# A change to a kernel

A Trainium2 kernel in raw Bass. Each change is traced through the code before it is run; then its result is given, and at the end why.

## The inputs

From the reference program:

~~~python
kernel_name = 'mk_dlrm_tower_d1_rec_r8_8edde9'
~~~

The reference program's inputs, by name, type and shape:

~~~text
r_bottom_mlp_out: float32 [2048, 128]
ids: int32 [2048, 27]
tbl_0: float32 [1250, 128]
tbl_1: float32 [125000, 128]
tbl_2: float32 [12500, 128]
tbl_3: float32 [1000, 128]
tbl_4: float32 [1000, 128]
tbl_5: float32 [12500, 128]
tbl_6: float32 [1250, 128]
tbl_7: float32 [12500, 128]
tbl_8: float32 [12500, 128]
tbl_9: float32 [1000, 128]
tbl_10: float32 [1250, 128]
tbl_11: float32 [1000, 128]
tbl_12: float32 [1250, 128]
tbl_13: float32 [1250, 128]
tbl_14: float32 [12500, 128]
tbl_15: float32 [12500, 128]
tbl_16: float32 [1250, 128]
tbl_17: float32 [1000, 128]
tbl_18: float32 [1000, 128]
tbl_19: float32 [1000, 128]
tbl_20: float32 [1000, 128]
tbl_21: float32 [12500, 128]
tbl_22: float32 [1000, 128]
tbl_23: float32 [1250, 128]
tbl_24: float32 [1000, 128]
tbl_25: float32 [1250, 128]
tbl_26: float32 [1250, 128]
W_top1: float32 [607, 512]
b_top1: float32 [512]
W_top2: float32 [512, 256]
b_top2: float32 [256]
W_top3: float32 [256, 1]
~~~

## The kernel

This version passes the check below.

~~~python
import concourse.bass as bass
from concourse import mybir
from contextlib import ExitStack
BATCH = 2048
DIM = 128
FEATURES = 27
ROWS = [1250, 125000, 12500, 1000, 1000, 12500, 1250, 12500, 12500, 1000, 1250, 1000, 1250, 1250,
        12500, 12500, 1250, 1000, 1000, 1000, 1000, 12500, 1000, 1250, 1000, 1250, 1250]
HIDDEN1, HIDDEN2 = 512, 256
STEP = 256
STEPS = BATCH // STEP
TILES = STEP // 128
NP = 8
PICK_ROWS, PICK_PART = 1000, 125
PICK_CHUNKS = PICK_ROWS // PICK_PART
PICKED = [f for f in range(FEATURES) if ROWS[f] == PICK_ROWS][:NP]
GATHERED = [f for f in range(FEATURES) if f not in PICKED]
SLOTS = GATHERED + PICKED
NG = len(GATHERED)
HALVES = 2
PASSES = [(0, 0), (1, 0), (0, 1)]
SLOT_PAD = 32
QUADS = 4
PROD_ROWS = (QUADS - 1) * SLOT_PAD + FEATURES
GROUPS = 128 // QUADS
GROUPS_PER_USE = 8
USES = GROUPS // GROUPS_PER_USE
COLS = TILES * GROUPS
SHIFTS = FEATURES // 2
WRAP = FEATURES + SHIFTS
CHUNKS = 3
SHIFTS_PER_CHUNK = 4
CUT = FEATURES // CHUNKS
PAIRS_PER_CHUNK = SHIFTS_PER_CHUNK * FEATURES + CUT
KC1 = 1 + CHUNKS
NC1, NC2 = HIDDEN1 // 128, HIDDEN2 // 128
TURN_WIDTH = 4
TURNS = -(-NG // TURN_WIDTH)
STAGES = 4
PICKS = [("pick", n, None) for n in range(NP)]
TURN = [[("turn", t * TURNS + n) for n in range(TURNS)] for t in range(TILES)]
PROD = [[("prod", t * USES + u) for u in range(USES)] for t in range(TILES)]
ALL = None
def mlp(tile):
    return ([("h1", n, tile) for n in range(NC1)], [("h2", n, tile) for n in range(NC2)], [("y", 0, tile)])
H1, H2, Y = mlp(ALL)
MLP = H1 + H2 + Y
def woven(a, b, lead):
    out, a, b = a[:lead], list(a[lead:]), list(b)
    while a or b:
        out = out + b[:1] + a[:1]
        a, b = a[1:], b[1:]
    return out
(H1_A, H2_A, Y_A), (H1_B, H2_B, Y_B) = mlp(0), mlp(1)
LAST_MLP = H1_A + H2_A + H1_B[:1] + Y_A + H1_B[1:] + H2_B + Y_B
OPENING, INNER, CLOSING, AFTER = "opening", "inner", "closing", "after"
ORDER = {
    OPENING: (woven(PICKS, TURN[0] + TURN[1][:1], 2) + TURN[1][1:2] + PROD[0][:2] + TURN[1][2:3] + PROD[0][2:]
              + TURN[1][3:] + PROD[1]),
    INNER: (woven(PICKS, TURN[0] + TURN[1][:1], 1) + TURN[1][1:2] + PROD[0] + woven(H1[:3], TURN[1][2:], 1) + H1[3:]
            + PROD[1][:1] + H2 + PROD[1][1:2] + Y + PROD[1][2:]),
    CLOSING: (woven(PICKS, TURN[0] + TURN[1][:1], 1) + TURN[1][1:2] + PROD[0] + TURN[1][2:] + H1[:1]
              + PROD[1] + H1[1:] + H2 + Y),
    AFTER: LAST_MLP,
}
SHARED = ("pick", "h1", "h2", "y")
def turn_width(q):
    return min(TURN_WIDTH, NG - TURN_WIDTH * (q % TURNS))
def shared_place(kind, item):
    return [x for x in ORDER[kind] if x[0] in SHARED].index(item)
def pair_rows():
    def row(i, k):
        a, b = SLOTS[i], SLOTS[(i + k) % FEATURES]
        hi, lo = max(a, b), min(a, b)
        return DIM + hi * (hi - 1) // 2 + lo
    rows = []
    for c in range(CHUNKS):
        for k in range(SHIFTS_PER_CHUNK * c + 1, SHIFTS_PER_CHUNK * (c + 1) + 1):
            rows += [row(i, k) for i in range(FEATURES)]
        rows += [row(i, SHIFTS) for i in range(CUT * c, CUT * (c + 1))]
    return rows
def build(nc, gather_ids, pick_ids, bottom_t, tables, w_bottom, w_pairs, b1, w2, b2, w3, out):
    fp32, f32r, i32 = mybir.dt.float32, mybir.dt.float32r, mybir.dt.int32
    ALU, ACT = mybir.AluOpType, mybir.ActivationFunctionType
    ctx = ExitStack()
    with ctx:
        def sb(name, shape, dt):
            return ctx.enter_context(nc.sbuf_tensor(name, shape, dt))
        def pb(name, shape, dt):
            return ctx.enter_context(nc.psum_tensor(name, shape, dt))
        def sem(name):
            return ctx.enter_context(nc.semaphore(name))
        gids_all = sb("gids_all", [128, STEPS, TILES * NG], i32)
        gids = [sb(f"gids{p}", [128, TILES * NG], i32) for p in range(2)]
        rows = sb("rows", [128, 2, TILES, NG * DIM], fp32)
        features = sb("features", [128, TILES, GROUPS, QUADS, SLOT_PAD], fp32)
        pids = sb("pids", [128, NP, STEP], i32)
        onehot = sb("onehot", [128, 2, PICK_CHUNKS, STEP], f32r)
        halves = sb("halves", [128, NP, HALVES, PICK_CHUNKS * DIM], f32r)
        products = sb("products", [128, FEATURES, COLS], fp32)
        x1 = sb("x1", [128, KC1, STEP], fp32)
        x1_half = [sb(f"x1_half{h}", [128, KC1, STEP], f32r) for h in range(HALVES)]
        w1_half = [sb(f"w1_half{h}", [128, KC1, HIDDEN1], f32r) for h in range(HALVES)]
        w2_sb = sb("w2_sb", [128, NC1, HIDDEN2], fp32)
        w3_sb = sb("w3_sb", [128, NC2], fp32)
        b1_sb = sb("b1_sb", [128, NC1], fp32)
        b2_sb = sb("b2_sb", [128, NC2], fp32)
        hid1 = sb("hid1", [128, NC1, STEP], fp32)
        hid2 = sb("hid2", [128, NC2, STEP], fp32)
        y_sb = sb("y_sb", [1, STEP], fp32)
        ident = sb("ident", [128, 128], fp32)
        row_id_i = sb("row_id_i", [128, PICK_CHUNKS], i32)
        row_id = sb("row_id", [128, PICK_CHUNKS], fp32)
        table_size = PICK_CHUNKS * DIM
        staged = [rows[0:PICK_PART, 1, n // 2, n % 2 * table_size:(n % 2 + 1) * table_size] for n in range(STAGES)]
        w1_staged = [hid1[:, n * HIDDEN1 // STEP:(n + 1) * HIDDEN1 // STEP, :].rearrange("p a b -> p (a b)")
                     for n in range(2)]
        turned = [pb(f"turned{n}", [128, TURN_WIDTH, 128], fp32) for n in range(2)]
        prods = [pb(f"prods{n}", [128, GROUPS_PER_USE, 128], fp32) for n in range(2)]
        shared = [pb(f"shared{n}", [128, 512], fp32) for n in range(2)]
        scratch = nc.dram_tensor("scratch", (128, WRAP, COLS), fp32, kind="Internal").ap()
        gids_loaded = sem("gids_loaded")
        gids_copied = sem("gids_copied")
        carried = sem("carried")
        pids_loaded = sem("pids_loaded")
        bottom_loaded = sem("bottom_loaded")
        table_loaded = [sem(f"table_loaded{n}") for n in range(STAGES)]
        weights_loaded = sem("weights_loaded")
        w1_loaded = [sem(f"w1_loaded{n}") for n in range(2)]
        w1_added = sem("w1_added")
        w1_split = sem("w1_split")
        w1_high = sem("w1_high")
        x1_high = sem("x1_high")
        x1_split = sem("x1_split")
        ident_zero = sem("ident_zero")
        ident_ready = sem("ident_ready")
        iota_ready = sem("iota_ready")
        consts_ready = sem("consts_ready")
        padded = sem("padded")
        high_ready = sem("high_ready")
        low_ready = sem("low_ready")
        gathered = [[sem(f"gathered{p}{q}") for q in range(TILES * TURNS)] for p in range(2)]
        onehot_ready = sem("onehot_ready")
        shared_full = sem("shared_full")
        shared_free = sem("shared_free")
        turned_full = sem("turned_full")
        turned_free = sem("turned_free")
        prods_full = sem("prods_full")
        prods_free = sem("prods_free")
        scratch_written = sem("scratch_written")
        pairs_loaded = sem("pairs_loaded")
        last_pairs_loaded = sem("last_pairs_loaded")
        y_stored = sem("y_stored")
        def of_tile(cols, tile):
            if tile is ALL:
                return cols
            return cols.rearrange("d (g t m) -> d g t m", g=QUADS, t=TILES)[:, :, tile, :]
        PAIR_LOADS = CHUNKS * (SHIFTS_PER_CHUNK + 1)
        WEIGHT_LOADS = 4
        def first(s):
            return type(s) is int and s == 0
        def shared_before(s):
            return 0 if first(s) else s * (NP + len(MLP)) - len(MLP)
        def shared_bank(s, par, place):
            return shared[place % 2 if first(s) else (par * (NP + len(MLP)) + len(MLP) + place) % 2]
        def run_steps(engine, body):
            body(0, 0, OPENING)
            with engine.Fori(0, (STEPS - 2) // 2) as i:
                body(i * 2 + 1, 1, INNER)
                body(i * 2 + 2, 0, INNER)
            body(STEPS - 1, 1, CLOSING)
        block = ctx.enter_context(nc.Block())
        @block.gpsimd
        def _(pool):
            nc.gpsimd.memset(ident[:, :], 0.0).then_inc(ident_zero, 1)
            nc.gpsimd.iota(row_id_i[:, :], pattern=[[1, PICK_CHUNKS]], base=0,
                           channel_multiplier=PICK_CHUNKS).then_inc(iota_ready, 1)
            pool.wait_ge(ident_zero, 1)
            nc.gpsimd.affine_select(out=ident[:, :], in_=ident[:, :], compare_op=ALU.not_equal, fill=1.0,
                                    base=0, pattern=[[-1, 128]], channel_multiplier=1).then_inc(ident_ready, 1)
            pool.wait_ge(gids_loaded, 16)
            nc.gpsimd.tensor_copy(gids[0][:, :], gids_all[:, 0, :]).then_inc(gids_copied, 1)
            def step(s, par, k, last=False):
                pool.wait_ge(gids_copied, s + 1)
                pool.sem_inc(carried, 1)
                for t in range(TILES):
                    if not k_is_0(k):
                        pool.wait_ge(turned_full, (s - 2) * (TILES * TURNS) + (t + 1) * TURNS)
                        pool.sem_inc(carried, 1)
                    elif par == 1:
                        pool.wait_ge(low_ready, NP)
                    for g, f in enumerate(GATHERED):
                        pool.indirect_dma_start(
                            rows[:, par, t, g * DIM:(g + 1) * DIM], None, tables[f][:, :],
                            bass.IndirectOffsetOnAxis(ap=gids[par][:, t * NG + g:t * NG + g + 1], axis=0),
                        ).then_inc(gathered[par][t * TURNS + g // TURN_WIDTH], 16)
                    if t == 0 and not last:
                        if not (k_is_0(k) and par == 0):
                            for q in range(TILES * TURNS):
                                pool.wait_ge(gathered[1 - par][q], 16 * turn_width(q) * (k + par))
                            pool.sem_inc(carried, 1)
                        nc.gpsimd.tensor_copy(gids[1 - par][:, :], gids_all[:, s + 1, :]).then_inc(gids_copied, 1)
            def k_is_0(k):
                return type(k) is int and k == 0
            step(0, 0, 0)
            step(1, 1, 0)
            with pool.Fori(1, STEPS // 2 - 1) as i:
                step(i * 2, 0, i)
                step(i * 2 + 1, 1, i)
            step(STEPS - 2, 0, STEPS // 2 - 1)
            step(STEPS - 1, 1, STEPS // 2 - 1, last=True)
        @block.sync
        def _(sp):
            def load_pids(s):
                sp.dma_start(pids[:, :, :], pick_ids[s, :, :].partition_broadcast(128)).then_inc(pids_loaded, 16)
            def load_bottom(s):
                sp.dma_start(x1[:, 0, :], bottom_t[s, :, :]).then_inc(bottom_loaded, 16)
            def store_y(s):
                sp.dma_start(out[s, :, :], y_sb[:, :]).then_inc(y_stored, 16)
            def finish_y(s, kind):
                sp.wait_ge(shared_free, shared_before(s) + shared_place(kind, Y[0]) + 1)
                store_y(s - 1)
                sp.wait_ge(y_stored, s * 16)
            sp.dma_start(gids_all[:, :, :], gather_ids[:, :, :]).then_inc(gids_loaded, 16)
            load_pids(0)
            for n, f in enumerate(PICKED):
                if n >= STAGES:
                    sp.wait_ge(low_ready, n - STAGES + 1)
                sp.dma_start(staged[n % STAGES], tables[f].rearrange("(p c) d -> p (c d)", p=PICK_PART)
                             ).then_inc(table_loaded[n % STAGES], 16)
            sp.dma_start(w1_staged[0], w_bottom[0, :, :]).then_inc(w1_loaded[0], 16)
            sp.dma_start(w1_staged[1], w_bottom[1, :, :]).then_inc(w1_loaded[1], 16)
            for c in range(CHUNKS):
                if c == 0:
                    sp.wait_ge(w1_added, 1)
                else:
                    sp.wait_ge(w1_split, c)
                sp.dma_start(w1_staged[(c + 1) % 2][0:PAIRS_PER_CHUNK, :], w_pairs[c, :, :]
                             ).then_inc(w1_loaded[(c + 1) % 2], 16)
            def relayout(s, tiles=range(TILES), loaded=pairs_loaded):
                t0, n_tiles = tiles[0], len(tiles)
                cols = slice(t0 * GROUPS, (t0 + n_tiles) * GROUPS)
                sp.wait_ge(prods_free, s * (TILES * USES) + (t0 + n_tiles) * USES)
                sp.dma_start(scratch[:, 0:FEATURES, cols], products[:, :, cols]).then_inc(scratch_written, 16)
                sp.dma_start(scratch[:, FEATURES:WRAP, cols], products[:, 0:SHIFTS, cols]).then_inc(scratch_written, 16)
                sp.wait_ge(scratch_written, s * 32 + 32 * (t0 + 1))
                by_quad = scratch.rearrange("(g i) j m -> g (i j m)", g=QUADS)
                one_on = (WRAP + 1) * COLS
                def diagonal(c, part, shift, i0, n):
                    start = i0 * one_on + shift * COLS
                    src = by_quad[:, start:start + n * one_on].rearrange("g (i x) -> i g x", i=n)[:, :, cols]
                    dst = x1[part:part + n, 1 + c, :].rearrange("q (g m) -> q g m", g=QUADS)[:, :, cols]
                    sp.dma_start(dst, src).then_inc(loaded, 16)
                for c in range(CHUNKS):
                    for r in range(SHIFTS_PER_CHUNK):
                        diagonal(c, r * FEATURES, SHIFTS_PER_CHUNK * c + r + 1, 0, FEATURES)
                    diagonal(c, SHIFTS_PER_CHUNK * FEATURES, SHIFTS, CUT * c, CUT)
            def step(s, par, kind):
                if kind != CLOSING:
                    sp.wait_ge(onehot_ready, s * NP + NP)
                    load_pids(s + 1)
                if kind == INNER:
                    finish_y(s, kind)
                elif kind == CLOSING:
                    sp.wait_ge(x1_split, s)
                load_bottom(s)
                if kind != CLOSING:
                    relayout(s)
                else:
                    relayout(s, [0])
                    relayout(s, [1], last_pairs_loaded)
                    finish_y(s, kind)
            run_steps(sp, step)
            sp.wait_ge(shared_free, shared_before(STEPS) + len(LAST_MLP))
            store_y(STEPS - 1)
            sp.wait_ge(y_stored, 16 * STEPS)
        @block.scalar
        def _(act):
            def load_weights():
                act.dma_start(w2_sb[:, :, :], w2.rearrange("(c p) n -> p c n", p=128)).then_inc(weights_loaded, 16)
                act.dma_start(w3_sb[:, :], w3[:, :]).then_inc(weights_loaded, 16)
                act.dma_start(b1_sb[:, :], b1[:, :]).then_inc(weights_loaded, 16)
                act.dma_start(b2_sb[:, :], b2[:, :]).then_inc(weights_loaded, 16)
            def high_half(n):
                act.wait_ge(table_loaded[n % STAGES], 16 * (n // STAGES + 1))
                nc.scalar.copy(halves[0:PICK_PART, n, 0, :], staged[n % STAGES]).then_inc(high_ready, 1)
            for n in range(STAGES):
                high_half(n)
                if n == 0:
                    load_weights()
            def copy_shared(s, par, kind, item):
                what, n, tile = item
                place = shared_place(kind, item)
                src = shared_bank(s, par, place)[:, 0:STEP if tile is ALL else 128]
                act.wait_ge(shared_full, shared_before(s) + place + 1)
                if item == H1[0]:
                    act.wait_ge(weights_loaded, 16 * WEIGHT_LOADS)
                    act.wait_ge(w1_split, KC1)
                if what == "pick":
                    ins = nc.scalar.copy(features[:, :, :, :, NG + n].rearrange("d t m g -> d g t m"),
                                         src.rearrange("d (g t m) -> d g t m", g=QUADS, t=TILES))
                elif what == "h1":
                    ins = nc.scalar.activation(of_tile(hid1[:, n, :], tile), src, ACT.Relu, bias=b1_sb[:, n:n + 1])
                elif what == "h2":
                    ins = nc.scalar.activation(of_tile(hid2[:, n, :], tile), src, ACT.Relu, bias=b2_sb[:, n:n + 1])
                else:
                    if kind == AFTER:
                        act.wait_ge(y_stored, 16 * (STEPS - 1))
                    ins = nc.scalar.copy(of_tile(y_sb[0:1, :], tile), src[0:1, :])
                ins.then_inc(shared_free, 1)
            def copy_turned(s, q):
                t, n = divmod(q, TURNS)
                act.wait_ge(turned_full, s * (TILES * TURNS) + q + 1)
                width = turn_width(q)
                dst = features[:, t, :, :, TURN_WIDTH * n:TURN_WIDTH * n + width].rearrange("d m g f -> d g m f")
                nc.scalar.copy(dst, turned[q % 2][:, 0:width, :].rearrange("d f (g m) -> d g m f", g=QUADS)
                               ).then_inc(turned_free, 1)
            def copy_products(s, q):
                t, u = divmod(q, USES)
                if q == 0 and first(s):
                    act.wait_ge(padded, 1)
                elif q == 0:
                    act.wait_ge(scratch_written, s * 32)
                act.wait_ge(prods_full, s * (TILES * USES) + q + 1)
                m0 = t * GROUPS + GROUPS_PER_USE * u
                for g in range(QUADS):
                    quad = slice(SLOT_PAD * g, min(SLOT_PAD * (g + 1), PROD_ROWS))
                    last = nc.scalar.copy(products[quad, :, m0:m0 + GROUPS_PER_USE].rearrange("p j m -> p m j"),
                                          prods[q % 2][quad, :, FEATURES * g:FEATURES * (g + 1)])
                last.then_inc(prods_free, 1)
            def step(s, par, kind):
                for item in ORDER[kind]:
                    if item[0] == "turn":
                        copy_turned(s, item[1])
                    elif item[0] == "prod":
                        copy_products(s, item[1])
                    else:
                        if kind == OPENING and item[1] + STAGES < NP:
                            high_half(item[1] + STAGES)
                        copy_shared(s, par, kind, item)
            run_steps(act, step)
            step(STEPS, 0, AFTER)
        @block.vector
        def _(dve):
            nc.vector.memset(features[:, :, :, :, FEATURES:SLOT_PAD], 0.0)
            nc.vector.memset(products[SLOT_PAD * (QUADS - 1):, :, :], 0.0).then_inc(padded, 1)
            dve.wait_ge(iota_ready, 1)
            nc.vector.tensor_copy(row_id[:, :], row_id_i[:, :]).then_inc(consts_ready, 1)
            dve.wait_ge(consts_ready, 1)
            def low_half(n):
                dve.wait_ge(high_ready, n + 1)
                nc.vector.tensor_tensor(halves[0:PICK_PART, n, 1, :], staged[n % STAGES],
                                        halves[0:PICK_PART, n, 0, :].bitcast(fp32),
                                        ALU.subtract).then_inc(low_ready, 1)
            def split_w1():
                for c in range(KC1):
                    used = slice(0, DIM if c == 0 else PAIRS_PER_CHUNK)
                    here = w1_staged[c % 2][used, :]
                    if c == 0:
                        for n in range(2):
                            dve.wait_ge(w1_loaded[n], 16)
                        nc.vector.tensor_tensor(here, here, w1_staged[1], ALU.add).then_inc(w1_added, 1)
                        dve.wait_ge(w1_added, 1)
                    else:
                        dve.wait_ge(w1_loaded[c % 2], 16 * (c // 2 + 1 + c % 2))
                    nc.vector.tensor_copy(w1_half[0][used, c, :], here).then_inc(w1_high, 1)
                    dve.wait_ge(w1_high, c + 1)
                    nc.vector.tensor_tensor(w1_half[1][used, c, :], here, w1_half[0][used, c, :].bitcast(fp32),
                                            ALU.subtract).then_inc(w1_split, 1)
            def split_x1(s, tile=ALL):
                if tile is not ALL:
                    dve.wait_ge(shared_full, shared_before(s) + shared_place(CLOSING, H1[-1]) + 1)
                dve.wait_ge(bottom_loaded, s * 16 + 16)
                if tile == 1:
                    dve.wait_ge(last_pairs_loaded, 16 * PAIR_LOADS)
                else:
                    dve.wait_ge(pairs_loaded, s * (16 * PAIR_LOADS) + 16 * PAIR_LOADS)
                splits = s + 1 if tile is ALL else s + 1 + tile
                blocks = [(slice(0, DIM), 0)] + [(slice(0, PAIRS_PER_CHUNK), 1 + c) for c in range(CHUNKS)]
                for used, c in blocks:
                    last = nc.vector.tensor_copy(of_tile(x1_half[0][used, c, :], tile), of_tile(x1[used, c, :], tile))
                last.then_inc(x1_high, 1)
                dve.wait_ge(x1_high, splits)
                for used, c in blocks:
                    last = nc.vector.tensor_tensor(of_tile(x1_half[1][used, c, :], tile), of_tile(x1[used, c, :], tile),
                                                   of_tile(x1_half[0][used, c, :], tile).bitcast(fp32), ALU.subtract)
                last.then_inc(x1_split, 1)
            def step(s, par, kind):
                dve.wait_ge(pids_loaded, s * 16 + 16)
                for n in range(NP):
                    if n >= 2:
                        if kind == OPENING:
                            low_half(n)
                        dve.wait_ge(shared_full, shared_before(s) + shared_place(kind, PICKS[n - 2]) + 1)
                    elif n == 0 and kind != OPENING:
                        dve.wait_ge(prods_full, (s - 1) * (TILES * USES) + 1)
                    for c in range(PICK_CHUNKS):
                        last = nc.vector.tensor_scalar(onehot[0:PICK_PART, (par * NP + n) % 2, c, :],
                                                       pids[0:PICK_PART, n, :],
                                                       row_id[0:PICK_PART, c:c + 1], None, ALU.is_equal)
                    last.then_inc(onehot_ready, 1)
                    if kind == OPENING and n == 1:
                        low_half(0)
                        low_half(1)
                if kind == OPENING:
                    split_w1()
                else:
                    split_x1(s - 1)
            run_steps(dve, step)
            for t in range(TILES):
                split_x1(STEPS - 1, t)
        @block.tensor
        def _(pe):
            pe.wait_ge(ident_ready, 1)
            def pick(s, par, n, dst):
                pe.wait_ge(onehot_ready, s * NP + n + 1)
                if first(s):
                    pe.wait_ge(low_ready, n + 1)
                for half in range(HALVES):
                    for c in range(PICK_CHUNKS):
                        last = nc.tensor.matmul(dst, halves[0:PICK_PART, n, half, c * DIM:(c + 1) * DIM],
                                                onehot[0:PICK_PART, (par * NP + n) % 2, c, :],
                                                start=(half == 0 and c == 0),
                                                stop=(half == HALVES - 1 and c == PICK_CHUNKS - 1))
                return last
            def layer1(s, n, tile, dst):
                cols = slice(128 * n, 128 * n + 128)
                if n == 0:
                    pe.wait_ge(w1_split, KC1)
                    pe.wait_ge(x1_split, s + (tile or 0))
                for c in range(KC1):
                    used = slice(0, DIM if c == 0 else PAIRS_PER_CHUNK)
                    for wh, xh in PASSES:
                        last = nc.tensor.matmul(dst, w1_half[wh][used, c, cols], of_tile(x1_half[xh][used, c, :], tile),
                                                start=(c == 0 and (wh, xh) == PASSES[0]),
                                                stop=(c == KC1 - 1 and (wh, xh) == PASSES[-1]))
                return last
            def layer2(n, tile, dst):
                for c in range(NC1):
                    last = nc.tensor.matmul(dst, w2_sb[:, c, 128 * n:128 * n + 128],
                                            of_tile(hid1[:, c, :], tile),
                                            start=(c == 0), stop=(c == NC1 - 1))
                return last
            def layer3(tile, dst):
                for c in range(NC2):
                    last = nc.tensor.matmul(dst, w3_sb[:, c:c + 1], of_tile(hid2[:, c, :], tile),
                                            start=(c == 0), stop=(c == NC2 - 1))
                return last
            def fill_shared(s, par, kind, item):
                what, n, tile = item
                place = shared_place(kind, item)
                dst = shared_bank(s, par, place)[:, 0:STEP if tile is ALL else 128]
                if not (first(s) and place < 2):
                    pe.wait_ge(shared_free, shared_before(s) + place - 1)
                if what == "pick":
                    last = pick(s, par, n, dst)
                elif what == "h1":
                    last = layer1(s, n, tile, dst)
                elif what == "h2":
                    pe.wait_ge(shared_free, shared_before(s) + shared_place(kind, mlp(tile)[0][-1]) + 1)
                    last = layer2(n, tile, dst)
                else:
                    pe.wait_ge(shared_free, shared_before(s) + shared_place(kind, mlp(tile)[1][-1]) + 1)
                    last = layer3(tile, dst[0:1, :])
                last.then_inc(shared_full, 1)
            def transpose_rows(s, par, q):
                t, n = divmod(q, TURNS)
                pe.wait_ge(gathered[par][q], (s - par) * (8 * turn_width(q)) + 16 * turn_width(q))
                if not (first(s) and q < 2):
                    pe.wait_ge(turned_free, s * (TILES * TURNS) + q - 1)
                for j in range(turn_width(q)):
                    g = TURN_WIDTH * n + j
                    last = nc.tensor.transpose(turned[q % 2][:, j, :], rows[:, par, t, g * DIM:(g + 1) * DIM],
                                               ident[:, :])
                last.then_inc(turned_full, 1)
            def pair_products(s, kind, q):
                t, u = divmod(q, USES)
                if u == 0:
                    pe.wait_ge(turned_free, s * (TILES * TURNS) + (t + 1) * TURNS)
                    if t == 0:
                        pe.wait_ge(shared_free, shared_before(s) + shared_place(kind, PICKS[-1]) + 1)
                if not (first(s) and q < 2):
                    pe.wait_ge(prods_free, s * (TILES * USES) + q - 1)
                for j in range(GROUPS_PER_USE):
                    group = features[:, t, GROUPS_PER_USE * u + j, :, :]
                    last = nc.tensor.matmul(prods[q % 2][0:PROD_ROWS, j, 0:QUADS * FEATURES], group.rearrange("d g f -> d (g f)")[:, 0:PROD_ROWS],
                                            group[:, :, 0:FEATURES], start=True, stop=True)
                last.then_inc(prods_full, 1)
            def step(s, par, kind):
                for item in ORDER[kind]:
                    if item[0] == "turn":
                        transpose_rows(s, par, item[1])
                    elif item[0] == "prod":
                        pair_products(s, kind, item[1])
                    else:
                        fill_shared(s, par, kind, item)
            run_steps(pe, step)
            step(STEPS, 0, AFTER)
def kernel(**inputs):
    import numpy as np
    import concourse.bacc as bacc
    from concourse.bass_utils import run_bass_kernel_spmd
    a = {name: np.asarray(x) for name, x in inputs.items()}
    ids, w1 = a["ids"], a["W_top1"]
    def in_product_order(x):
        return x.reshape(STEPS, TILES, QUADS, GROUPS, -1).transpose(0, 2, 1, 3, 4).reshape(STEPS, STEP, -1)
    laid = {
        "gather_ids": ids[:, GATHERED].reshape(STEPS, TILES, 128, NG).transpose(2, 0, 1, 3)
                      .reshape(128, STEPS, TILES * NG),
        "pick_ids": in_product_order(ids[:, PICKED]).transpose(0, 2, 1),
        "bottom_t": in_product_order(a["r_bottom_mlp_out"]).transpose(0, 2, 1),
        "w_bottom": np.stack([w1[:DIM], w1[-DIM:]]),
        "w_pairs": w1[pair_rows()].reshape(CHUNKS, PAIRS_PER_CHUNK, HIDDEN1),
        "b1": a["b_top1"].reshape(NC1, 128).T,
        "w2": a["W_top2"],
        "b2": a["b_top2"].reshape(NC2, 128).T,
        "w3": a["W_top3"].reshape(NC2, 128).T,
    }
    laid.update({f"tbl_{f}": a[f"tbl_{f}"] for f in range(FEATURES)})
    laid = {name: np.ascontiguousarray(x) for name, x in laid.items()}
    nc = bacc.Bacc("TRN2", target_bir_lowering=False, num_devices=1)
    ap = {name: nc.dram_tensor(f"in_{name}", x.shape, mybir.dt.from_np(x.dtype), kind="ExternalInput").ap()
          for name, x in laid.items()}
    out = nc.dram_tensor("out_y", (STEPS, 1, STEP), mybir.dt.float32, kind="ExternalOutput").ap()
    build(nc, ap["gather_ids"], ap["pick_ids"], ap["bottom_t"], [ap[f"tbl_{f}"] for f in range(FEATURES)],
          ap["w_bottom"], ap["w_pairs"], ap["b1"], ap["w2"], ap["b2"], ap["w3"], out)
    r = run_bass_kernel_spmd(nc, [{f"in_{name}": x for name, x in laid.items()}], core_ids=[0])
    y = r.results[0]["out_y"].reshape(STEPS, QUADS, TILES, GROUPS)
    return y.transpose(0, 2, 1, 3).reshape(BATCH, 1)
~~~

## The check

Each version is built for the chip and then run in the instruction-level simulator with its race detector on. The run must end, and the outputs must be finite and agree with the reference within bounds. A version can fail by a data race, a semaphore race, a deadlock, NaN or inf, wrong values, a read of memory that it has not written, or a refusal by the build. The simulator fills memory that was never written with NaN and refuses most reads of bytes that still belong to an earlier tile.

## Change 1, to the kernel above

~~~diff
--- before.py
+++ after.py
@@ -37,13 +37,10 @@
 TURN_WIDTH = 4
 TURNS = -(-NG // TURN_WIDTH)
 STAGES = 4
-PICKS = [("pick", n, None) for n in range(NP)]
+PICKS = [("pick", n) for n in range(NP)]
 TURN = [[("turn", t * TURNS + n) for n in range(TURNS)] for t in range(TILES)]
 PROD = [[("prod", t * USES + u) for u in range(USES)] for t in range(TILES)]
-ALL = None
-def mlp(tile):
-    return ([("h1", n, tile) for n in range(NC1)], [("h2", n, tile) for n in range(NC2)], [("y", 0, tile)])
-H1, H2, Y = mlp(ALL)
+H1, H2, Y = [("h1", n) for n in range(NC1)], [("h2", n) for n in range(NC2)], [("y", 0)]
 MLP = H1 + H2 + Y
 def woven(a, b, lead):
     out, a, b = a[:lead], list(a[lead:]), list(b)
@@ -51,23 +48,27 @@
         out = out + b[:1] + a[:1]
         a, b = a[1:], b[1:]
     return out
-(H1_A, H2_A, Y_A), (H1_B, H2_B, Y_B) = mlp(0), mlp(1)
-LAST_MLP = H1_A + H2_A + H1_B[:1] + Y_A + H1_B[1:] + H2_B + Y_B
 OPENING, INNER, CLOSING, AFTER = "opening", "inner", "closing", "after"
 ORDER = {
     OPENING: (woven(PICKS, TURN[0] + TURN[1][:1], 2) + TURN[1][1:2] + PROD[0][:2] + TURN[1][2:3] + PROD[0][2:]
               + TURN[1][3:] + PROD[1]),
     INNER: (woven(PICKS, TURN[0] + TURN[1][:1], 1) + TURN[1][1:2] + PROD[0] + woven(H1[:3], TURN[1][2:], 1) + H1[3:]
             + PROD[1][:1] + H2 + PROD[1][1:2] + Y + PROD[1][2:]),
-    CLOSING: (woven(PICKS, TURN[0] + TURN[1][:1], 1) + TURN[1][1:2] + PROD[0] + TURN[1][2:] + H1[:1]
-              + PROD[1] + H1[1:] + H2 + Y),
-    AFTER: LAST_MLP,
+    CLOSING: (woven(PICKS, TURN[0] + TURN[1][:1], 1) + TURN[1][1:2] + woven(PROD[0], TURN[1][2:], 1) + PROD[1]
+              + H1 + H2 + Y),
+    AFTER: MLP,
 }
 SHARED = ("pick", "h1", "h2", "y")
 def turn_width(q):
     return min(TURN_WIDTH, NG - TURN_WIDTH * (q % TURNS))
 def shared_place(kind, item):
     return [x for x in ORDER[kind] if x[0] in SHARED].index(item)
+PAIR_READS = []
+for _c in range(CHUNKS):
+    PAIR_READS += [(_c, r * FEATURES, SHIFTS_PER_CHUNK * _c + r + 1, 0, FEATURES) for r in range(SHIFTS_PER_CHUNK)]
+    PAIR_READS += [(_c, SHIFTS_PER_CHUNK * FEATURES, SHIFTS, CUT * _c, CUT)]
+LAST_BY_POOL = 4
+ALL_TILES = list(range(TILES))
 def pair_rows():
     def row(i, k):
         a, b = SLOTS[i], SLOTS[(i + k) % FEATURES]
@@ -149,13 +150,18 @@
         prods_free = sem("prods_free")
         scratch_written = sem("scratch_written")
         pairs_loaded = sem("pairs_loaded")
+        last_scratch_written = sem("last_scratch_written")
+        last_pairs_by_pool = sem("last_pairs_by_pool")
         last_pairs_loaded = sem("last_pairs_loaded")
         y_stored = sem("y_stored")
-        def of_tile(cols, tile):
-            if tile is ALL:
-                return cols
-            return cols.rearrange("d (g t m) -> d g t m", g=QUADS, t=TILES)[:, :, tile, :]
-        PAIR_LOADS = CHUNKS * (SHIFTS_PER_CHUNK + 1)
+        def of_tiles(cols, tiles):
+            return cols.rearrange("d (g t m) -> d g t m", g=QUADS, t=TILES)[:, :, tiles[0]:tiles[-1] + 1, :]
+        def tile_block(rows_of, n_rows, tiles):
+            flat = rows_of.rearrange("p j c -> p (j c)")
+            cols = len(tiles) * GROUPS
+            start = tiles[0] * GROUPS * n_rows
+            return flat[:, start:start + n_rows * cols].rearrange("p (j c) -> p j c", j=n_rows)
+        PAIR_LOADS = len(PAIR_READS)
         WEIGHT_LOADS = 4
         def first(s):
             return type(s) is int and s == 0
@@ -163,6 +169,19 @@
             return 0 if first(s) else s * (NP + len(MLP)) - len(MLP)
         def shared_bank(s, par, place):
             return shared[place % 2 if first(s) else (par * (NP + len(MLP)) + len(MLP) + place) % 2]
+        def write_scratch(queue, tiles, written):
+            src, dst = tile_block(products, FEATURES, tiles), tile_block(scratch, WRAP, tiles)
+            queue.dma_start(dst[:, 0:FEATURES, :], src).then_inc(written, 16)
+            queue.dma_start(dst[:, FEATURES:WRAP, :], src[:, 0:SHIFTS, :]).then_inc(written, 16)
+        def read_scratch(queue, tiles, reads, loaded):
+            cols = len(tiles) * GROUPS
+            by_quad = scratch.rearrange("(g i) j c -> g (i j c)", g=QUADS)
+            one_on = WRAP * COLS + cols
+            for c, part, shift, i0, n in reads:
+                start = tiles[0] * GROUPS * WRAP + i0 * one_on + shift * cols
+                src = by_quad[:, start:start + n * one_on].rearrange("g (i x) -> i g x", i=n)[:, :, 0:cols]
+                dst = of_tiles(x1[part:part + n, 1 + c, :], tiles).rearrange("q g t m -> q g (t m)")
+                queue.dma_start(dst, src).then_inc(loaded, 16)
         def run_steps(engine, body):
             body(0, 0, OPENING)
             with engine.Fori(0, (STEPS - 2) // 2) as i:
@@ -209,6 +228,9 @@
                 step(i * 2 + 1, 1, i)
             step(STEPS - 2, 0, STEPS // 2 - 1)
             step(STEPS - 1, 1, STEPS // 2 - 1, last=True)
+            pool.wait_ge(x1_split, STEPS - 1)
+            pool.wait_ge(last_scratch_written, 32)
+            read_scratch(pool, [1], PAIR_READS[-LAST_BY_POOL:], last_pairs_by_pool)
         @block.sync
         def _(sp):
             def load_pids(s):
@@ -237,24 +259,11 @@
                     sp.wait_ge(w1_split, c)
                 sp.dma_start(w1_staged[(c + 1) % 2][0:PAIRS_PER_CHUNK, :], w_pairs[c, :, :]
                              ).then_inc(w1_loaded[(c + 1) % 2], 16)
-            def relayout(s, tiles=range(TILES), loaded=pairs_loaded):
-                t0, n_tiles = tiles[0], len(tiles)
-                cols = slice(t0 * GROUPS, (t0 + n_tiles) * GROUPS)
-                sp.wait_ge(prods_free, s * (TILES * USES) + (t0 + n_tiles) * USES)
-                sp.dma_start(scratch[:, 0:FEATURES, cols], products[:, :, cols]).then_inc(scratch_written, 16)
-                sp.dma_start(scratch[:, FEATURES:WRAP, cols], products[:, 0:SHIFTS, cols]).then_inc(scratch_written, 16)
-                sp.wait_ge(scratch_written, s * 32 + 32 * (t0 + 1))
-                by_quad = scratch.rearrange("(g i) j m -> g (i j m)", g=QUADS)
-                one_on = (WRAP + 1) * COLS
-                def diagonal(c, part, shift, i0, n):
-                    start = i0 * one_on + shift * COLS
-                    src = by_quad[:, start:start + n * one_on].rearrange("g (i x) -> i g x", i=n)[:, :, cols]
-                    dst = x1[part:part + n, 1 + c, :].rearrange("q (g m) -> q g m", g=QUADS)[:, :, cols]
-                    sp.dma_start(dst, src).then_inc(loaded, 16)
-                for c in range(CHUNKS):
-                    for r in range(SHIFTS_PER_CHUNK):
-                        diagonal(c, r * FEATURES, SHIFTS_PER_CHUNK * c + r + 1, 0, FEATURES)
-                    diagonal(c, SHIFTS_PER_CHUNK * FEATURES, SHIFTS, CUT * c, CUT)
+            def relayout(s, tiles=ALL_TILES):
+                sp.wait_ge(prods_free, s * (TILES * USES) + (tiles[-1] + 1) * USES)
+                write_scratch(sp, tiles, scratch_written)
+                sp.wait_ge(scratch_written, s * 32 + 32)
+                read_scratch(sp, tiles, PAIR_READS, pairs_loaded)
             def step(s, par, kind):
                 if kind != CLOSING:
                     sp.wait_ge(onehot_ready, s * NP + NP)
@@ -268,10 +277,11 @@
                     relayout(s)
                 else:
                     relayout(s, [0])
-                    relayout(s, [1], last_pairs_loaded)
+                    sp.wait_ge(last_scratch_written, 32)
+                    read_scratch(sp, [1], PAIR_READS[:-LAST_BY_POOL], last_pairs_loaded)
                     finish_y(s, kind)
             run_steps(sp, step)
-            sp.wait_ge(shared_free, shared_before(STEPS) + len(LAST_MLP))
+            sp.wait_ge(shared_free, shared_before(STEPS) + len(MLP))
             store_y(STEPS - 1)
             sp.wait_ge(y_stored, 16 * STEPS)
         @block.scalar
@@ -289,9 +299,9 @@
                 if n == 0:
                     load_weights()
             def copy_shared(s, par, kind, item):
-                what, n, tile = item
+                what, n = item
                 place = shared_place(kind, item)
-                src = shared_bank(s, par, place)[:, 0:STEP if tile is ALL else 128]
+                src = shared_bank(s, par, place)[:, 0:STEP]
                 act.wait_ge(shared_full, shared_before(s) + place + 1)
                 if item == H1[0]:
                     act.wait_ge(weights_loaded, 16 * WEIGHT_LOADS)
@@ -300,13 +310,13 @@
                     ins = nc.scalar.copy(features[:, :, :, :, NG + n].rearrange("d t m g -> d g t m"),
                                          src.rearrange("d (g t m) -> d g t m", g=QUADS, t=TILES))
                 elif what == "h1":
-                    ins = nc.scalar.activation(of_tile(hid1[:, n, :], tile), src, ACT.Relu, bias=b1_sb[:, n:n + 1])
+                    ins = nc.scalar.activation(hid1[:, n, :], src, ACT.Relu, bias=b1_sb[:, n:n + 1])
                 elif what == "h2":
-                    ins = nc.scalar.activation(of_tile(hid2[:, n, :], tile), src, ACT.Relu, bias=b2_sb[:, n:n + 1])
+                    ins = nc.scalar.activation(hid2[:, n, :], src, ACT.Relu, bias=b2_sb[:, n:n + 1])
                 else:
                     if kind == AFTER:
                         act.wait_ge(y_stored, 16 * (STEPS - 1))
-                    ins = nc.scalar.copy(of_tile(y_sb[0:1, :], tile), src[0:1, :])
+                    ins = nc.scalar.copy(y_sb[0:1, :], src[0:1, :])
                 ins.then_inc(shared_free, 1)
             def copy_turned(s, q):
                 t, n = divmod(q, TURNS)
@@ -315,25 +325,32 @@
                 dst = features[:, t, :, :, TURN_WIDTH * n:TURN_WIDTH * n + width].rearrange("d m g f -> d g m f")
                 nc.scalar.copy(dst, turned[q % 2][:, 0:width, :].rearrange("d f (g m) -> d g m f", g=QUADS)
                                ).then_inc(turned_free, 1)
-            def copy_products(s, q):
+            def copy_products(s, q, kind):
                 t, u = divmod(q, USES)
                 if q == 0 and first(s):
                     act.wait_ge(padded, 1)
                 elif q == 0:
                     act.wait_ge(scratch_written, s * 32)
                 act.wait_ge(prods_full, s * (TILES * USES) + q + 1)
-                m0 = t * GROUPS + GROUPS_PER_USE * u
+                if kind == CLOSING:
+                    dst, m0 = tile_block(products, FEATURES, [t]), GROUPS_PER_USE * u
+                else:
+                    dst, m0 = products, t * GROUPS + GROUPS_PER_USE * u
                 for g in range(QUADS):
                     quad = slice(SLOT_PAD * g, min(SLOT_PAD * (g + 1), PROD_ROWS))
-                    last = nc.scalar.copy(products[quad, :, m0:m0 + GROUPS_PER_USE].rearrange("p j m -> p m j"),
+                    last = nc.scalar.copy(dst[quad, :, m0:m0 + GROUPS_PER_USE].rearrange("p j m -> p m j"),
                                           prods[q % 2][quad, :, FEATURES * g:FEATURES * (g + 1)])
                 last.then_inc(prods_free, 1)
+                if kind == CLOSING and q == TILES * USES - 1:
+                    act.wait_ge(prods_free, STEPS * (TILES * USES))
+                    act.wait_ge(pairs_loaded, s * (16 * PAIR_LOADS))
+                    write_scratch(act, [t], last_scratch_written)
             def step(s, par, kind):
                 for item in ORDER[kind]:
                     if item[0] == "turn":
                         copy_turned(s, item[1])
                     elif item[0] == "prod":
-                        copy_products(s, item[1])
+                        copy_products(s, item[1], kind)
                     else:
                         if kind == OPENING and item[1] + STAGES < NP:
                             high_half(item[1] + STAGES)
@@ -367,23 +384,24 @@
                     dve.wait_ge(w1_high, c + 1)
                     nc.vector.tensor_tensor(w1_half[1][used, c, :], here, w1_half[0][used, c, :].bitcast(fp32),
                                             ALU.subtract).then_inc(w1_split, 1)
-            def split_x1(s, tile=ALL):
-                if tile is not ALL:
+            def split_x1(s, tiles=ALL_TILES):
+                if type(s) is int and s == STEPS - 1:
                     dve.wait_ge(shared_full, shared_before(s) + shared_place(CLOSING, H1[-1]) + 1)
                 dve.wait_ge(bottom_loaded, s * 16 + 16)
-                if tile == 1:
-                    dve.wait_ge(last_pairs_loaded, 16 * PAIR_LOADS)
-                else:
+                if tiles[0] == 0:
                     dve.wait_ge(pairs_loaded, s * (16 * PAIR_LOADS) + 16 * PAIR_LOADS)
-                splits = s + 1 if tile is ALL else s + 1 + tile
+                else:
+                    dve.wait_ge(last_pairs_loaded, 16 * (PAIR_LOADS - LAST_BY_POOL))
+                    dve.wait_ge(last_pairs_by_pool, 16 * LAST_BY_POOL)
+                splits = s + 1 + tiles[0]
                 blocks = [(slice(0, DIM), 0)] + [(slice(0, PAIRS_PER_CHUNK), 1 + c) for c in range(CHUNKS)]
                 for used, c in blocks:
-                    last = nc.vector.tensor_copy(of_tile(x1_half[0][used, c, :], tile), of_tile(x1[used, c, :], tile))
+                    last = nc.vector.tensor_copy(of_tiles(x1_half[0][used, c, :], tiles), of_tiles(x1[used, c, :], tiles))
                 last.then_inc(x1_high, 1)
                 dve.wait_ge(x1_high, splits)
                 for used, c in blocks:
-                    last = nc.vector.tensor_tensor(of_tile(x1_half[1][used, c, :], tile), of_tile(x1[used, c, :], tile),
-                                                   of_tile(x1_half[0][used, c, :], tile).bitcast(fp32), ALU.subtract)
+                    last = nc.vector.tensor_tensor(of_tiles(x1_half[1][used, c, :], tiles), of_tiles(x1[used, c, :], tiles),
+                                                   of_tiles(x1_half[0][used, c, :], tiles).bitcast(fp32), ALU.subtract)
                 last.then_inc(x1_split, 1)
             def step(s, par, kind):
                 dve.wait_ge(pids_loaded, s * 16 + 16)
@@ -408,7 +426,7 @@
                     split_x1(s - 1)
             run_steps(dve, step)
             for t in range(TILES):
-                split_x1(STEPS - 1, t)
+                split_x1(STEPS - 1, [t])
         @block.tensor
         def _(pe):
             pe.wait_ge(ident_ready, 1)
@@ -423,45 +441,45 @@
                                                 start=(half == 0 and c == 0),
                                                 stop=(half == HALVES - 1 and c == PICK_CHUNKS - 1))
                 return last
-            def layer1(s, n, tile, dst):
+            def layer1(s, n, kind, dst):
                 cols = slice(128 * n, 128 * n + 128)
                 if n == 0:
                     pe.wait_ge(w1_split, KC1)
-                    pe.wait_ge(x1_split, s + (tile or 0))
+                    pe.wait_ge(x1_split, s if kind != AFTER else s - 1 + TILES)
                 for c in range(KC1):
                     used = slice(0, DIM if c == 0 else PAIRS_PER_CHUNK)
                     for wh, xh in PASSES:
-                        last = nc.tensor.matmul(dst, w1_half[wh][used, c, cols], of_tile(x1_half[xh][used, c, :], tile),
+                        last = nc.tensor.matmul(dst, w1_half[wh][used, c, cols], x1_half[xh][used, c, :],
                                                 start=(c == 0 and (wh, xh) == PASSES[0]),
                                                 stop=(c == KC1 - 1 and (wh, xh) == PASSES[-1]))
                 return last
-            def layer2(n, tile, dst):
+            def layer2(n, dst):
                 for c in range(NC1):
                     last = nc.tensor.matmul(dst, w2_sb[:, c, 128 * n:128 * n + 128],
-                                            of_tile(hid1[:, c, :], tile),
+                                            hid1[:, c, :],
                                             start=(c == 0), stop=(c == NC1 - 1))
                 return last
-            def layer3(tile, dst):
+            def layer3(dst):
                 for c in range(NC2):
-                    last = nc.tensor.matmul(dst, w3_sb[:, c:c + 1], of_tile(hid2[:, c, :], tile),
+                    last = nc.tensor.matmul(dst, w3_sb[:, c:c + 1], hid2[:, c, :],
                                             start=(c == 0), stop=(c == NC2 - 1))
                 return last
             def fill_shared(s, par, kind, item):
-                what, n, tile = item
+                what, n = item
                 place = shared_place(kind, item)
-                dst = shared_bank(s, par, place)[:, 0:STEP if tile is ALL else 128]
+                dst = shared_bank(s, par, place)[:, 0:STEP]
                 if not (first(s) and place < 2):
                     pe.wait_ge(shared_free, shared_before(s) + place - 1)
                 if what == "pick":
                     last = pick(s, par, n, dst)
                 elif what == "h1":
-                    last = layer1(s, n, tile, dst)
+                    last = layer1(s, n, kind, dst)
                 elif what == "h2":
-                    pe.wait_ge(shared_free, shared_before(s) + shared_place(kind, mlp(tile)[0][-1]) + 1)
-                    last = layer2(n, tile, dst)
-                else:
-                    pe.wait_ge(shared_free, shared_before(s) + shared_place(kind, mlp(tile)[1][-1]) + 1)
-                    last = layer3(tile, dst[0:1, :])
+                    pe.wait_ge(shared_free, shared_before(s) + shared_place(kind, H1[-1]) + 1)
+                    last = layer2(n, dst)
+                else:
+                    pe.wait_ge(shared_free, shared_before(s) + shared_place(kind, H2[-1]) + 1)
+                    last = layer3(dst[0:1, :])
                 last.then_inc(shared_full, 1)
             def transpose_rows(s, par, q):
                 t, n = divmod(q, TURNS)
~~~

### Trace

1. Hunks in order.
 - Items lose their tile field. LAST_MLP goes: AFTER becomes `MLP` and CLOSING is rewoven.
 - `PAIR_READS` (15 tuples) and `LAST_BY_POOL = 4` are new.
 - Two semaphores are added: `last_scratch_written` and `last_pairs_by_pool`.
 - `of_tiles`, `tile_block`, `write_scratch` and `read_scratch` replace the inline addressing of `products`, `scratch` and `x1`.
 - gpsimd: after its last step it reads `scratch` tile 1 into `x1`.
 - sync: `relayout` is shortened; in the closing step it does tile 0, then eleven tile 1 reads. The final count uses `len(MLP)`.
 - scalar: full-width MLP copies; `products` is laid out by tile in CLOSING; it issues the tile 1 scratch write.
 - vector: `split_x1` takes tile lists and waits on both tile 1 semaphores.
 - tensor: full-width layers; AFTER waits for `s - 1 + TILES`.

2. Orders. `PICKED` takes eight of the ten 1000-row tables, so NG = 19 and TURNS = 5. `woven(PROD[0], TURN[1][2:], 1)` gives prod0, turn7, prod1, turn8, prod2, turn9, prod3. Do all turns still precede PROD[1]? Yes, and `pe.wait_ge(turned_free, s * (TILES * TURNS) + (t + 1) * TURNS)` asks 70 + 10 = 80. Turns 7 to 9 write `features[:, 1]`, while prods 0 to 3 read `features[:, 0]`. Both engines walk the same `ORDER`, so the q-1 waits on `turned_free` and `prods_free` advance together.

3. Shared counts. A step has 8 + 7 = 15 shared items, so `shared_before(7)` = 98 and `shared_before(8)` = 113. AFTER adds 7, giving 120; the end wait is 113 + 7 = 120. Banks: for s = 8, par = 0, `(7 + place) % 2` matches (113 + place) % 2. Place 0 of AFTER waits for 112 freed, which covers the previous use of that bank. H2 waits for H1[-1] freed, Y for H2[-1], so no layer reads unfinished hidden rows.

4. `tile_block` addresses. `products` is 27 x 64 = 1728 elements per partition: tile 0 is 0..863, tile 1 is 864..1727. `scratch` rows hold 40 x 64 = 2560: tile 0 is 0..1279, tile 1 is 1280..2559. With all tiles, start 0 and width 64 give the old layout back. The helper calls `rearrange` on `products` itself, a tensor handle, where earlier lines indexed first. The programming model writes `tensor.rearrange(...)` in its slicing examples, so the call fits what is described; it remains the small build risk.

5. Diagonals. `one_on = WRAP * COLS + cols` is 2592 for one tile. Element i starts at i*2560 + (i + shift)*32, plus 1280 for tile 1: row i, slot i + shift. The largest slot is 26 + 13 = 39, ending at 1280 in the tile, so tile 0 reads never enter tile 1. The farthest slice end is 1280 + 27*2592 + 13*32 = 71680, inside 32*2560 = 81920. With both tiles one_on is 2624 and the end 27*2624 + 832 = 71680. The destination `"q g t m -> q g (t m)"` merges t stride 32 with m count 32, so columns stay g, t, m. Shapes are [n, 4, cols] on both sides.

6. New `products` layout against the old DMA. Step 6's write reads all of `products`; the closing copy q = 0 executes `act.wait_ge(scratch_written, s * 32)`, 224 = 7 x 32, so both writes of every earlier step have landed. Next, sync waits `prods_free` 56 + 4 = 60 and reads 0..863 while scalar fills 864..1727. Disjoint. Rows 123 to 127 still hold the memset zeros, because that memset covers every column.

7. Could scalar's scratch write overtake reads or writes of step 6? It waits `prods_free` 64 = 8 x 8, which covers its own copies, then `act.wait_ge(pairs_loaded, s * (16 * PAIR_LOADS))` = 7 x 240 = 1680, the end of all step 6 reads. Could tile 0 increments of step 7 meet that wait instead? Sync issues those only after `sp.wait_ge(x1_split, s)` at 7, which follows vector's own wait for 1680. The value is therefore reached first by the old increments. Step 6's scratch writes were covered at q = 0. Sync's tile 0 overwrite is protected by the same `x1_split` wait.

8. Tile 1 handoff. `last_scratch_written` has only scalar's two DMAs, 32 in all, and sync and gpsimd both wait for 32. The DMA page of the Trainium skill says that the full increment means the data has landed, and that the same queue does not order a DMA that reads what an earlier DMA wrote; both readers use the full count. Those two writes cover slots 0..26 and 27..39, every slot read.

9. `x1` overwrites. Gpsimd waits `x1_split` at 7, and sync has waited there too, so step 6's readers are done. Sync makes 15 - 4 = 11 reads for 176; gpsimd makes 4 for 64. Vector waits `16 * (PAIR_LOADS - LAST_BY_POOL)` and `16 * LAST_BY_POOL`, exactly those. Tile 0 split reads other columns than those landing. Gpsimd's copies are DRAM to SBUF fp32 without a cast, so its no-PSUM rule is not touched.

10. Splits. Steps 0 to 6 use ALL_TILES: `splits = s + 1`. The closing pair gives 8 and 9. Loop values are not ints and the call `split_x1(s - 1)` in CLOSING has 6, so the extra `shared_full` wait belongs only to step 7: 98 + 11 + 1 = 110, after every CLOSING layer 1 read of `x1_half`. AFTER waits 8 - 1 + 2 = 9, so 256 columns are written before the full-width matmul. `of_tiles` has three free dims (g, t, m); the vector operand page of the Trainium skill gives tensor_tensor three 3-D patterns, which these fit, the partition being carried apart.

11. Deadlock search. Scalar's new wait for 1680 sits before H1 of CLOSING. Step 6's reads need sync's `finish_y(6)`, satisfied by Y of INNER step 6, which scalar passed already; nothing there needs CLOSING's H1. Sync's wait for 32 needs PROD[1] and step 6's reads; PROD[1] needs picks, turns, gathers, PROD[0] and step 6's scratch writes, and none of these needs CLOSING's H1. `finish_y(7)` then needs Y of CLOSING, whose layer 1 wants `x1_split` 7, reached by vector after its picks. Gpsimd's tail stands after its last gathers, so it holds nothing back.

12. `y_sb`. AFTER's copy waits `y_stored` 112, supplied by `store_y(6)` in `finish_y(7)`; the last store follows `shared_free` 120. The CLOSING copy follows `store_y(5)` through load_bottom(6) and the split of step 6. Both close.

13. Forecast. The riskiest new access is scalar's tile 1 write into `scratch`, closed by `act.wait_ge(pairs_loaded, s * (16 * PAIR_LOADS))` together with the q = 0 wait. No overlap, miscount or cycle was found; the handle `rearrange` is the chief residue. A pass is expected.

Verdict before the run: it passes the check (chance of passing: 86 in 100).

### Result

The version passed the check.

## Why change 1 passed

A near version failed with a data race:

~~~text
RaceCondition: Single-core race (core 0)
WRITE(scratch) without proper synchronization with prior op READ(scratch) that updates pairs_loaded to 1456, but this WRITE only waited on pairs_loaded >= 1440. Both are SDMA packets (numbered per (queue, engine) ring, over the whole run, in the order their producers registered them): prior is packets on HWDGE queue of SP (qSPDynamicHW) engines 0,1,2,3,4,5,6,7,8 (#139 on engine 0); current is packets on HWDGE queue of Activation (qActDynamicHW) engines 0,1,2,3,4,5,6,7,8,9,10,11,12,13,14,15 (#4 on engine 0): different DMA queues, and nothing but a waited semaphore orders packets across queues.  [cut]
[cut]
~~~

From that version to this one (the hunks that bear on the fault; 6 others are left out):

~~~diff
--- before.py
+++ after.py
@@ -341,5 +344,6 @@
                 if kind == CLOSING and q == TILES * USES - 1:
                     act.wait_ge(prods_free, STEPS * (TILES * USES))
-                    write_scratch(act, [t])
+                    act.wait_ge(pairs_loaded, s * (16 * PAIR_LOADS))
+                    write_scratch(act, [t], last_scratch_written)
             def step(s, par, kind):
                 for item in ORDER[kind]:
~~~

The easiest place to break was scalar's tile 1 write into `scratch` in the closing step. Step 6's diagonal reads still use the two-tile layout: row i takes slot i + shift at 64 elements each, so slots 20 and up lie in 1280..2559, exactly the part that write replaces. It goes out on the Activation queue; the reads go out on SP's.

`act.wait_ge(pairs_loaded, s * (16 * PAIR_LOADS))` keeps it right: 7 x 240 = 1680, the end of step 6's reads. Step 7's reads cannot fill that count early, since sync issues them after `sp.wait_ge(x1_split, s)`, itself downstream of 1680.

The near version lacked this line. There scalar knew only what H1 of the last INNER step gave it: `x1_split` 6, hence 6 x 240 = 1440. The message names that figure and the read that raises 1440 to 1456, step 6's first. The rule is in the message: only a waited semaphore orders packets across queues. The DMA page of the Trainium skill also requires the completion semaphore.

In the starting kernel sync issued both tiles' writes after its own `x1_split` wait. The `last_scratch_written` argument is also part of the printed difference, but the printed message does not report on it.

On a chip. No chip run of this version is shown, and a pass in the simulator leaves that open.

The trace in hindsight. The forecast was right. Step 7 decided it: it named the new wait, computed 1680, and asked whether step 7's own increments could meet it, closing that by `x1_split` at 7. The near version's message confirms that this read-before-write order was the live risk. Recounted: 113 and 120 for the shared counts, 71680 as the farthest slice end, 60 and 64 on `prods_free`, 176 and 64 for the tile 1 loads, 110 on `shared_full`, 9 on `x1_split`, 112 on `y_stored`. The result settles step 4's open doubt: `rearrange` called on the tensor handle `products` builds. It also bears out step 11's search for a cycle.

To carry over. When a DMA write moves from one issuing queue to another, list the waits the old issuer had already passed, and check that the new issuer waits for the full count of every earlier read of those bytes, including reads made in an older layout.
